# Two gated attention layers with routed expert feed-forward blocks

A Trainium2 kernel in raw Bass, and a series of changes to it. Each change is traced through the code, then its result is given.

`attention0` walks 16 batches of 8 head groups in a software pipeline: in each step the tensor, vector, scalar and GPSIMD engines work on groups that lie a fixed number of steps back, and `live` opens and closes the pipeline at the two ends. The tensor engine projects, transposes, scores and weighs into eight PSUM tensors. The scalar engine evacuates several of them and takes the exponentials, the vector engine does statistics, normalisation, rounding and the residual, and GPSIMD computes the scales, the keys and the fourth head's softmax division. Group n uses slot 0 or 1 of many SBUF buffers, one of four slots of `qn` and one of eight of `kv`. Nothing but counting semaphores orders the engines: a producer raises its semaphore once per group or batch (twice per batch for the two passes of statistics on `x`), and a consumer waits for n + 1, or through `reach` for the count that frees a slot.

## The inputs

The reference program's inputs, by name, type and shape:

~~~text
x: float32 [16, 128, 256]
ctx_2048: float32 [16, 128, 256]
mask_BxS2_bf1: bool [16, 128]
g_xattn: float32 [2]
g_ffn: float32 [2]
L0_xattn_ln_w: float32 [256]
L0_xattn_ln_b: float32 [256]
L0_xattn_wq: float32 [2048, 256]
L0_xattn_wq_scale: float32 []
L0_xattn_q_in_scale: float32 [256]
L0_xattn_wqx: float32 [2048, 256]
L0_xattn_wqx_scale: float32 []
L0_xattn_qx_in_scale: float32 [256]
L0_xattn_wk: float32 [1024, 256]
L0_xattn_wk_scale: float32 []
L0_xattn_k_in_scale: float32 [256]
L0_xattn_wv: float32 [1024, 256]
L0_xattn_wv_scale: float32 []
L0_xattn_v_in_scale: float32 [256]
L0_xattn_w_kv_x: float32 [2048, 256]
L0_xattn_qln_w: float32 [128]
L0_xattn_qln_b: float32 [128]
L0_xattn_kln_w: float32 [128]
L0_xattn_kln_b: float32 [128]
L0_xattn_qxln_w: float32 [128]
L0_xattn_qxln_b: float32 [128]
L0_xattn_kxln_w: float32 [128]
L0_xattn_kxln_b: float32 [128]
L0_xattn_wproj: float32 [256, 4096]
L0_xattn_proj_w_scale: float32 []
L0_xattn_proj_in_scale: float32 []
L0_xattn_proj_smooth: float32 [4096]
L0_ffn_gate_w: float32 [16, 256]
L0_ffn_expert_gate_up: float32 [16, 352, 256]
L0_ffn_expert_down: float32 [16, 256, 176]
L0_ffn_shared_gate_up: float32 [1408, 256]
L0_ffn_shared_down: float32 [256, 704]
L0_ffn_shared_gate_vec: float32 [1, 256]
L1_xattn_Wq: float32 [256, 256]
L1_xattn_Wk: float32 [256, 64]
L1_xattn_Wv: float32 [256, 64]
L1_xattn_Wo: float32 [256, 256]
L1_ffn_gate_w: float32 [8, 256]
L1_ffn_w1: float32 [8, 256, 176]
L1_ffn_w2: float32 [8, 176, 256]
L1_ffn_w3: float32 [8, 256, 176]
L1_ffn_sw1: float32 [256, 176]
L1_ffn_sw2: float32 [176, 256]
L1_ffn_sw3: float32 [256, 176]
~~~

## The kernel

This version passes the check below. Parts that the changes do not touch are left out, as marked.

~~~python
from contextlib import ExitStack
import concourse.bass as bass
from concourse import mybir
F32, BF16, F16 = mybir.dt.float32, mybir.dt.bfloat16, mybir.dt.float16
U16, U8 = mybir.dt.uint16, mybir.dt.uint8
ALU = mybir.AluOpType
ACT = mybir.ActivationFunctionType
AX = mybir.AxisListType.X
P = 128
B, S, D = 16, 128, 256
KT = D // P
G, HPG, DH = 8, 2, 128
NT0, NT1 = 28, 13
E0, K0, E1, K1 = 16, 4, 8, 2
ROUTED_SCALE = 2.5
H1, G1, DH1 = 16, 4, 16
CH = 4
NC = B // CH
EPS = 1e-5
FP8_MAX = 448.0
QS = 2.0 ** -8
WS = 2.0 ** 6
ROUND = 1.5 * 2.0 ** 30
VEC = {}
# ... lines 25 to 27 left out
NVEC = sum(n for _, n in VEC.values())
def reach(eng, sem, value):
    if not isinstance(value, int) or value > 0:
        eng.wait_ge(sem, value)
# ... lines 32 to 35 left out
class Memory:
    def __init__(self, nc, ctx):
        self.nc, self.ctx, self.sems = nc, ctx, []
    def sb(self, name, shape, dt):
        return self.ctx.enter_context(self.nc.sbuf_tensor(name, shape, dt))
    def ps(self, name, shape, dt):
        return self.ctx.enter_context(self.nc.psum_tensor(name, shape, dt))
    def sem(self, name):
        self.sems.append(self.ctx.enter_context(self.nc.semaphore(name)))
        return self.sems[-1]
# ... lines 46 to 51 left out
def split_weights(nc, mem, tag, chunks, extra_sync=None, extra_vector=None, extra_pool=None):
    RING = 4
# ... lines 54 to 118 left out
def attention0(nc, mem, r):
    SCALE = float(DH) ** -0.5
    w4, wkv, wproj, ctxp, x, ident, vec = r["w4"], r["wkvx"], r["wproj"], r["ctx"], r["x"], r["ident"], r["vecs"]
    with ExitStack() as ctx:
        m = Memory(nc, ctx)
# ... lines 124 to 127 left out
        xh = m.sb("xh", [P, D], F32)
        xh2 = m.sb("xh2", [P, D], F32)
        xl = m.sb("xl", [P, KT, S], F32)
        xscaled = m.sb("xscaled", [P, 4, KT, S], BF16)
        xclip = m.sb("xclip", [P, 4, KT, S], F16)
        xq = m.sb("xq", [P, 4, KT, S], F16)
        st = m.sb("st", [P, 6, 6], F32)
        mv = m.sb("mv", [P, 2, 6, 2], F32)
        ve = m.sb("ve", [P, 6], F32)
        negmean = m.sb("negmean", [P, 2], F32)
        rs = m.sb("rs", [P, 2, 6], F32)
        nb = m.sb("nb", [P, 2, 2], F32)
        qn = m.sb("qn", [P, 4, 4, DH], F32)
        kv = m.sb("kv", [P, 8, 4, DH], F32)
        qT = m.sb("qT", [P, 2, 4, S], F32)
        kT = m.sb("kT", [P, 2, 2, S], F32)
        top = m.sb("top", [P, 4], F32)
        ntop = m.sb("ntop", [P, 2, 4], F32)
        prob = m.sb("prob", [P, 2, 4, S], F32)
        total = m.sb("total", [P, 2, 4], F32)
        rtotal = m.sb("rtotal", [P, 4], F32)
        pT = m.sb("pT", [P, 2, 4, S], F32)
        oscaled = m.sb("oscaled", [P, 4, S], BF16)
        oclip = m.sb("oclip", [P, 4, S], F16)
        catq = m.sb("catq", [P, 2, 4, S], F16)
        bq = m.ps("bq", [P, 4, DH], F32)
        bk = m.ps("bk", [P, 4, DH], F32)
        bqT = m.ps("bqT", [P, 4, S], F32)
        bkT = m.ps("bkT", [P, 4, S], F32)
        bS = m.ps("bS", [P, 4, S], F32)
        bP = m.ps("bP", [P, 4, S], F32)
        bO = m.ps("bO", [P, 4, S], F32)
        bY = m.ps("bY", [P, 2, D], F32)
        q_projected, k_projected = m.sem("q_projected"), m.sem("k_projected")
        stats_taken, moments_ready, scales_ready = m.sem("stats_taken"), m.sem("moments_ready"), m.sem("scales_ready")
        ve_ready, rs_ready, negmean_ready = m.sem("ve_ready"), m.sem("rs_ready"), m.sem("negmean_ready")
        q_taken, k_taken = m.sem("q_taken"), m.sem("k_taken")
        q_normed, k_normed = m.sem("q_normed"), m.sem("k_normed")
        q_turned, k_turned = m.sem("q_turned"), m.sem("k_turned")
        qT_ready, kT_ready = m.sem("qT_ready"), m.sem("kT_ready")
        scored, top_found, ntop_ready = m.sem("scored"), m.sem("top_found"), m.sem("ntop_ready")
# ... lines 169 to 177 left out
        def n_of(b, off):
            return b * G + off
        def pipeline(eng, step):
            for g in range(G):
                step(0, g, lambda lag, g=g: g >= lag, True)
            with eng.Fori(1, B - 1) as b:
                for g in range(G):
                    step(b, g, lambda lag: True, True)
            for g in range(G):
                step(B - 1, g, lambda lag: True, False)
            for g in range(7):
                step(B, g, lambda lag, g=g: g < lag, False)
        ctx_block = ExitStack()
        block = ctx_block.enter_context(nc.Block())
        @block.tensor
        def _(pe):
            def turn_x(b):
                reach(pe, xl_ready, b)
                pe.wait_ge(xh2_ready, b + 1)
                for k in range(KT):
                    done = nc.tensor.transpose(bY[:, 1, k * P:(k + 1) * P], xh2[:, k * P:(k + 1) * P], ident)
                done.then_inc(x_turned, 1)
            def turn_qk(b, off):
                n, t = n_of(b, off), off % 2
                reach(pe, qT_ready, n)
                pe.wait_ge(q_normed, n + 1)
                for h in range(4):
                    done = nc.tensor.transpose(bqT[:, h, :], qn[:, off % 4, h, :], ident)
                done.then_inc(q_turned, 1)
                reach(pe, kT_ready, n)
                pe.wait_ge(k_normed, n + 1)
                for j in range(2):
                    done = nc.tensor.transpose(bkT[:, j, :], kv[:, off % 8, 2 * j, :], ident)
                done.then_inc(k_turned, 1)
            def project(b, g):
                n = n_of(b, g)
                if g == 0:
                    pe.wait_ge(xq_ready, b + 1)
                reach(pe, q_taken, n)
                for j in range(2):
                    for a in range(KT * 2):
                        k, part = a // 2, a % 2
                        done = nc.tensor.matmul(bq[:, 2 * j:2 * j + 2, :].rearrange("p a b -> p (a b)"),
                                                xq[:, j, k, :], w4[j][part][:, k, g * 256:(g + 1) * 256],
                                                start=(a == 0), stop=(a == 3))
                done.then_inc(q_projected, 1)
                reach(pe, k_taken, n)
                for j in range(2, 4):
                    for a in range(KT * 2):
                        k, part = a // 2, a % 2
                        nc.tensor.matmul(bk[:, j - 2, :], xq[:, j, k, :],
                                         w4[j][part][:, k, g * 128:(g + 1) * 128],
                                         start=(a == 0), stop=(a == 3))
                pairs = [(k, cp, wp) for k in range(KT) for cp, wp in ((0, 0), (0, 1), (1, 0))]
                for a, (k, cp, wp) in enumerate(pairs):
                    done = nc.tensor.matmul(bk[:, 2:4, :].rearrange("p a b -> p (a b)"), ctxp[cp][:, k, b, :],
                                            wkv[wp][:, k, g * 256:(g + 1) * 256],
                                            start=(a == 0), stop=(a == len(pairs) - 1))
                done.then_inc(k_projected, 1)
            def score(b, off):
                n, t = n_of(b, off), off % 2
                reach(pe, exp_done, n)
                pe.wait_ge(qT_ready, n + 1)
                pe.wait_ge(kT_ready, n + 1)
                for h in range(4):
                    done = nc.tensor.matmul(bS[:, h, :], qT[:, t, h, :], kT[:, t, h // HPG, :], start=True, stop=True)
                done.then_inc(scored, 1)
            def turn_p(b, off):
                n, t = n_of(b, off), off % 2
                reach(pe, pT_ready, n)
                pe.wait_ge(p_normed, n + 1)
                pe.wait_ge(p_last_normed, n + 1)
                for h in range(4):
                    done = nc.tensor.transpose(bP[:, h, :], prob[:, t, h, :], ident)
                done.then_inc(p_turned, 1)
            def weigh_v(b, off):
                n, t = n_of(b, off), off % 2
                reach(pe, o_taken, n)
                pe.wait_ge(pT_ready, n + 1)
                for j in range(2):
                    done = nc.tensor.matmul(bO[:, 2 * j:2 * j + 2, :].rearrange("p a b -> p (a b)"),
                                            kv[:, off % 8, 2 * j + 1, :],
                                            pT[:, t, 2 * j:2 * j + 2, :].rearrange("p a b -> p (a b)"),
                                            start=True, stop=True)
                done.then_inc(o_ready, 1)
            def project_out(b, off, more):
                n, t, g = n_of(b, off), off % 2, off % G
                pe.wait_ge(cat_ready, n + 1)
                if g == 0:
                    reach(pe, y_added, b)
                    if more:
                        pe.wait_ge(xl_ready, b + 2)
                for h in range(4):
                    for part in range(2):
                        done = nc.tensor.matmul(bY[:, 0, :], catq[:, t, h, :], wproj[part][:, g, h, :],
                                                start=(g == 0 and h == 0 and part == 0),
                                                stop=(g == G - 1 and h == 3 and part == 1))
                done.then_inc(projected, 1)
            def step(b, g, live, more):
                if live(4):
                    score(b, g - 4)
                if live(6):
                    weigh_v(b, g - 6)
                if live(7):
                    project_out(b, g - 7, more)
                if more and g == 6:
                    turn_x(b + 1)
                if live(0):
                    project(b, g)
                if live(5):
                    turn_p(b, g - 5)
                if live(2):
                    turn_qk(b, g - 2)
            turn_x(0)
            pipeline(pe, step)
        @block.vector
        def _(dve):
            def v(name, i):
                return vec[:, VEC[name][0] + i:VEC[name][0] + i + 1]
            def x_first_stats(b):
                nc.vector.bn_stats(xst[:, 0, :], x[:, b, :]).then_inc(x_stats, 1)
                dve.wait_ge(x_stats, b * 2 + 1)
                dve.sem_inc(waited, 1)
                nc.vector.bn_aggr(xmv[:, 0, :], xst[:, 0, :]).then_inc(x_moments, 1)
            def x_first_norm(b):
                dve.wait_ge(x_rs, b * 2 + 1)
                nc.vector.tensor_scalar(xh[:], x[:, b, :], xmv[:, 0, 0:1], xrs[:, 0, :],
                                        ALU.subtract, ALU.mult).then_inc(xh_ready, 1)
                dve.wait_ge(xh_ready, b + 1)
                nc.vector.bn_stats(xst[:, 1, :], xh[:]).then_inc(x_stats, 1)
                dve.wait_ge(x_stats, b * 2 + 2)
                dve.sem_inc(waited, 1)
                nc.vector.bn_aggr(xmv[:, 1, :], xst[:, 1, :]).then_inc(x_moments, 1)
            def x_second_norm(b):
                dve.wait_ge(x_rs, b * 2 + 2)
                nc.vector.tensor_scalar(xh2[:], xh[:], xmv[:, 1, 0:1], xrs[:, 1, :],
                                        ALU.subtract, ALU.mult).then_inc(xh2_ready, 1)
            def take_x(b):
                reach(dve, x_scaled, b)
                dve.wait_ge(x_turned, b + 1)
                for k in range(KT):
                    done = nc.vector.tensor_scalar(xl[:, k, :], bY[:, 1, k * P:(k + 1) * P], v("ln_w", k), v("ln_b", k),
                                                   ALU.mult, ALU.add)
                done.then_inc(xl_ready, 1)
            def x_clip(b):
                reach(dve, xq_ready, b)
                dve.wait_ge(x_scaled, b + 1)
                nc.vector.tensor_scalar(xclip[:], xscaled[:], FP8_MAX * QS, -FP8_MAX * QS,
                                        ALU.min, ALU.max).then_inc(x_clipped, 1)
            def x_round(b):
                reach(dve, k_projected, n_of(b, 0))
                dve.wait_ge(x_clipped, b + 1)
                nc.vector.tensor_scalar(xq[:].bitcast(U16), xclip[:].bitcast(U16), ROUND, -ROUND,
                                        ALU.add, ALU.add).then_inc(xq_ready, 1)
            def q_stats(b, off):
                n, t = n_of(b, off), off % 2
                reach(dve, moments_ready, n)
                dve.wait_ge(q_taken, n + 1)
                for h in range(4):
                    nc.vector.bn_stats(st[:, h, :], qn[:, off % 4, h, :])
            def k_stats(b, off):
                n = n_of(b, off)
                dve.wait_ge(k_taken, n + 1)
                nc.vector.bn_stats(st[:, 4, :], kv[:, off % 8, 0, :])
                nc.vector.bn_stats(st[:, 5, :], kv[:, off % 8, 2, :]).then_inc(stats_taken, 1)
            def moments(b, off):
                n, t = n_of(b, off), off % 2
                dve.wait_ge(stats_taken, n + 1)
                dve.sem_inc(waited, 1)
                for h in range(6):
                    done = nc.vector.bn_aggr(mv[:, t, h, :], st[:, h, :])
                done.then_inc(moments_ready, 1)
            def norm_q(b, off):
                n, t = n_of(b, off), off % 2
                dve.wait_ge(rs_ready, n + 1)
                for h in range(4):
                    done = nc.vector.tensor_scalar(qn[:, off % 4, h, :], qn[:, off % 4, h, :], mv[:, t, h, 0:1],
                                                   rs[:, t, h:h + 1], ALU.subtract, ALU.mult)
                done.then_inc(q_normed, 1)
            def invert_total(b, off):
                n, t = n_of(b, off), off % 2
                reach(dve, p_normed, n)
                reach(dve, p_last_normed, n)
                dve.wait_ge(exp_done, n + 1)
                nc.vector.reciprocal(rtotal[:], total[:, t, :]).then_inc(rtotal_ready, 1)
            def norm_p(b, off):
                n, t = n_of(b, off), off % 2
                dve.wait_ge(rtotal_ready, n + 1)
                for h in range(3):
                    done = nc.vector.tensor_scalar(prob[:, t, h, :], prob[:, t, h, :], rtotal[:, h:h + 1], None, ALU.mult)
                done.then_inc(p_normed, 1)
            def find_top(b, off):
                n, t = n_of(b, off), off % 2
                reach(dve, ntop_ready, n)
                dve.wait_ge(scored, n + 1)
                nc.vector.tensor_reduce(top[:], bS[:], AX, ALU.max).then_inc(top_found, 1)
            def negate_top(b, off):
                n, t = n_of(b, off), off % 2
                dve.wait_ge(top_found, n + 1)
                nc.vector.tensor_scalar(ntop[:, t, :], top[:], -SCALE, None, ALU.mult).then_inc(ntop_ready, 1)
            def smooth_out(b, off):
                n, g = n_of(b, off), off % G
                reach(dve, o_clipped, n)
                dve.wait_ge(o_ready, n + 1)
                smooth = r["rsmooth"][:, 4 * g:4 * g + 4].unsqueeze(2).broadcast_to([P, 4, S])
                nc.vector.tensor_tensor(oscaled[:], bO[:], smooth, ALU.mult).then_inc(o_taken, 1)
            def clip_out(b, off):
                n = n_of(b, off)
                reach(dve, cat_ready, n)
                dve.wait_ge(o_taken, n + 1)
                nc.vector.tensor_scalar(oclip[:], oscaled[:], FP8_MAX * QS, -FP8_MAX * QS,
                                        ALU.min, ALU.max).then_inc(o_clipped, 1)
            def round_out(b, off):
                n, t = n_of(b, off), off % 2
                reach(dve, projected, n - 1)
                dve.wait_ge(o_clipped, n + 1)
                nc.vector.tensor_scalar(catq[:, t].bitcast(U16), oclip[:].bitcast(U16), ROUND, -ROUND,
                                        ALU.add, ALU.add).then_inc(cat_ready, 1)
            def add_y(b):
                dve.wait_ge(projected, n_of(b, G))
                nc.vector.scalar_tensor_tensor(out=x[:, b, :], in0=bY[:, 0, :], scalar=r["gate"][:, 0:1],
                                               in1=x[:, b, :], op0=ALU.mult, op1=ALU.add).then_inc(y_added, 1)
            def step(b, g, live, more):
                if live(5):
                    invert_total(b, g - 5)
                if live(7):
                    round_out(b, g - 7)
                if live(0) and g == 0:
                    x_round(b)
                if live(5):
                    norm_p(b, g - 5)
                if live(4):
                    find_top(b, g - 4)
                if live(2):
                    norm_q(b, g - 2)
                if live(4):
                    negate_top(b, g - 4)
                if live(1):
                    q_stats(b, g - 1)
                if more and g == 6:
                    take_x(b + 1)
                if live(7) and g == 6:
                    add_y(b - 1)
                if live(1):
                    k_stats(b, g - 1)
                if more and g == 2:
                    x_first_stats(b + 1)
                if live(6):
                    smooth_out(b, g - 6)
                if live(1):
                    moments(b, g - 1)
                if more and g == 3:
                    x_first_norm(b + 1)
                if more and g == 4:
                    x_second_norm(b + 1)
                if live(6):
                    clip_out(b, g - 6)
                if more and g == 7:
                    x_clip(b + 1)
            x_first_stats(0)
            x_first_norm(0)
            x_second_norm(0)
            take_x(0)
            x_clip(0)
            pipeline(dve, step)
        @block.gpsimd
        def _(pool):
            def x_scales(b, i):
                pool.wait_ge(x_moments, b * 2 + i + 1)
                nc.gpsimd.tensor_tensor(xve[:, i, :], xmv[:, i, 1:2], r["eps"][:, 0:1], ALU.add).then_inc(x_ve, 1)
                pool.wait_ge(x_ve, b * 2 + i + 1)
                nc.gpsimd.tensor_tensor(xrs[:, i, :], xve[:, i, :], r["half"][:, 0:1], ALU.pow).then_inc(x_rs, 1)
            def scales(b, off):
                n, t = n_of(b, off), off % 2
                pool.wait_ge(moments_ready, n + 1)
                nc.gpsimd.tensor_tensor(ve[:], mv[:, t, :, 1], r["eps"][:, 0:6], ALU.add).then_inc(ve_ready, 1)
                nc.gpsimd.tensor_scalar(negmean[:], mv[:, t, 4:6, 0], -1.0, None, ALU.mult).then_inc(negmean_ready, 1)
                pool.wait_ge(ve_ready, n + 1)
                nc.gpsimd.tensor_tensor(rs[:, t, :], ve[:], r["half"][:, 0:6], ALU.pow).then_inc(rs_ready, 1)
                pool.wait_ge(negmean_ready, n + 1)
                pool.wait_ge(rs_ready, n + 1)
                nc.gpsimd.tensor_tensor(nb[:, t, :], negmean[:], rs[:, t, 4:6], ALU.mult).then_inc(scales_ready, 1)
                pool.wait_ge(scales_ready, n + 1)
                pool.sem_inc(pool_waited, 1)
                for j in range(2):
                    key = kv[:, off % 8, 2 * j, :]
                    done = nc.gpsimd.tensor_scalar(key, key, rs[:, t, 4 + j:5 + j], nb[:, t, j:j + 1], ALU.mult, ALU.add)
                done.then_inc(k_normed, 1)
            def norm_p_last(b, off):
                n, t = n_of(b, off), off % 2
                pool.wait_ge(rtotal_ready, n + 1)
                pool.sem_inc(pool_waited, 1)
                nc.gpsimd.tensor_scalar(prob[:, t, 3, :], prob[:, t, 3, :], rtotal[:, 3:4], None,
                                        ALU.mult).then_inc(p_last_normed, 1)
            def step(b, g, live, more):
                if live(5):
                    norm_p_last(b, g - 5)
                if live(1):
                    scales(b, g - 1)
                if more and g == 2:
                    x_scales(b + 1, 0)
                if more and g == 3:
                    x_scales(b + 1, 1)
            x_scales(0, 0)
            x_scales(0, 1)
            pipeline(pool, step)
        @block.scalar
        def _(act):
            def v(name, i):
                return vec[:, VEC[name][0] + i:VEC[name][0] + i + 1]
            def x_scale(b):
                reach(act, x_clipped, b)
                act.wait_ge(xl_ready, b + 1)
                for j in range(4):
                    for k in range(KT):
                        done = nc.scalar.activation(xscaled[:, j, k, :], xl[:, k, :], ACT.Copy,
                                                    scale=r["rin"][:, 2 * j + k:2 * j + k + 1])
                done.then_inc(x_scaled, 1)
            def take_qk(b, off):
                n, t = n_of(b, off), off % 2
                reach(act, scored, n - 1)
                act.wait_ge(q_turned, n + 1)
                for j, name in enumerate(("qln", "qxln")):
                    done = nc.scalar.activation(qT[:, t, 2 * j:2 * j + 2, :], bqT[:, 2 * j:2 * j + 2, :], ACT.Identity,
                                                bias=v(name, 1), scale=v(name, 0))
                done.then_inc(qT_ready, 1)
                act.wait_ge(k_turned, n + 1)
                for j, name in enumerate(("kln", "kxln")):
                    done = nc.scalar.activation(kT[:, t, j, :], bkT[:, j, :], ACT.Identity,
                                                bias=v(name, 1), scale=v(name, 0))
                done.then_inc(kT_ready, 1)
            def take_pT(b, off):
                n, t = n_of(b, off), off % 2
                reach(act, o_ready, n - 1)
                act.wait_ge(p_turned, n + 1)
                nc.scalar.copy(pT[:, t], bP[:]).then_inc(pT_ready, 1)
            def take_raw(b, g):
                n, t = n_of(b, g), g % 2
                reach(act, q_turned, n - 3)
                act.wait_ge(q_projected, n + 1)
                nc.scalar.copy(qn[:, g % 4], bq[:]).then_inc(q_taken, 1)
                reach(act, o_ready, n - 7)
                act.wait_ge(k_projected, n + 1)
                nc.scalar.copy(kv[:, g % 8], bk[:]).then_inc(k_taken, 1)
            def exponents(b, off):
                n, t = n_of(b, off), off % 2
                reach(act, p_turned, n - 1)
                act.wait_ge(ntop_ready, n + 1)
                for h in range(4):
                    done = nc.scalar.activation(prob[:, t, h, :], bS[:, h, :], ACT.Exp, bias=ntop[:, t, h:h + 1],
                                                scale=SCALE, accum_out=total[:, t, h:h + 1])
                done.then_inc(exp_done, 1)
            def step(b, g, live, more):
                if live(4):
                    exponents(b, g - 4)
                if live(5):
                    take_pT(b, g - 5)
                if live(0):
                    take_raw(b, g)
                if live(2):
                    take_qk(b, g - 2)
                if more and g == 6:
                    x_scale(b + 1)
            x_scale(0)
            pipeline(act, step)
        ctx_block.close()
        m.clear_sems(r['spent'])
def normalise(nc, r, tag, route=None, chunks=(), load_more=None):
    x, xT, ident = r["x"], r["xT"], r["ident"]
    RING, STAGE, EARLY = 4, 1024, 6
    of_pool = [q for q in range(len(chunks)) if q % 5 == 0 and q > 0]
    of_dve = [q for q in range(len(chunks)) if q not in of_pool]
    with ExitStack() as ctx:
# ... lines 551 to 557 left out
        def staged(q):
# ... lines 559 to 562 left out
            return stage[k % RING][:, 0:n], loaded[k % RING], 16 * (k // RING + 1)
        st = m.sb(f"{tag}_st", [P, B, 6], F32)
        mv = m.sb(f"{tag}_mv", [P, B, 2], F32)
        ve = m.sb(f"{tag}_ve", [P, B], F32)
        rs = m.sb(f"{tag}_rs", [P, B], F32)
        xn = m.sb(f"{tag}_xn", [P, 2, 2, D], F32)
        bx = [m.ps(f"{tag}_bx{i}", [P, KT, 2, S], F32) for i in range(2)]
        stats, moments, ve_ready, rs_ready = (m.sem(f"{tag}_{n}") for n in ("stats", "moments", "ve", "rs"))
        normed, turned, high_ready, low_ready = (m.sem(f"{tag}_{n}") for n in ("normed", "turned", "high", "low"))
        PAIRS = B // 2
        if route:
            E, K, NE = route["experts"], route["picks"], route["columns"]
            NL = route["logits"]
            W = E + 8 - K
# ... lines 577 to 584 left out
            total = m.sb(f"{tag}_total", [P, 3, B], F32)
            score = m.sb(f"{tag}_score", [P, B, W], F32)
            best = m.sb(f"{tag}_best", [P, B, 8], F32)
            rest = m.sb(f"{tag}_rest", [P, B, W], F32)
# ... lines 589 to 614 left out
        def _(pool):
            pool.wait_ge(moments, 1)
            nc.gpsimd.tensor_tensor(ve[:], mv[:, :, 1], r["eps16"][:], ALU.add).then_inc(ve_ready, 1)
            pool.wait_ge(ve_ready, 1)
            nc.gpsimd.tensor_tensor(rs[:], ve[:], r["half"][:, 0:16], ALU.pow).then_inc(rs_ready, 1)
            for i, q in enumerate(of_pool):
# ... lines 621 to 625 left out
                nc.gpsimd.tensor_tensor(chunks[q][2], w, chunks[q][1], ALU.subtract).then_inc(pool_low, 1)
        @block.tensor
        def _(pe):
            def turn(n, u):
                reach(pe, low_ready, n - 1)
                pe.wait_ge(normed, n + 1)
                for j in range(2):
                    for k in range(KT):
                        done = nc.tensor.transpose(bx[u][:, k, j, :], xn[:, u, j, k * P:(k + 1) * P], ident)
                done.then_inc(turned, 1)
            def logits(n, u):
# ... lines 637 to 642 left out
                for q in range(2):
                    for j, (k, a, c) in enumerate(terms):
                        done = nc.tensor.matmul(bl[u][:, q, :], xT[a][:, k, n * 2 + q, :], gw[c][:, k, :],
                                                start=(j == 0), stop=(j == len(terms) - 1))
                done.then_inc(logits_ready, 1)
# ... lines 648 to 650 left out
            if route:
                pe.wait_ge(cw_ready, 1)
                for b in range(B):
                    done = nc.tensor.transpose(bc[b // 8][:, b % 8, :], parts[:, b].rearrange("p a e -> p (a e)"),
                                               r["ident16"])
                done.then_inc(cw_turned, 1)
# ... lines 657 to 684 left out
        def _(dve):
# ... lines 686 to 691 left out
            with dve.Fori(0, B // 4) as i:
                for u in range(4):
                    done = nc.vector.bn_stats(st[:, i * 4 + u, :], x[:, i * 4 + u, :])
                done.then_inc(stats, 1)
            dve.wait_ge(stats, B // 4)
            for b in range(B):
                done = nc.vector.bn_aggr(mv[:, b, :], st[:, b, :])
            done.then_inc(moments, 1)
            for q in of_dve:
                if q < EARLY:
                    split_low(q)
            dve.wait_ge(rs_ready, 1)
            def norm(n, u):
                reach(dve, turned, n - 1)
                for j in range(2):
                    b = n * 2 + j
                    done = nc.vector.tensor_scalar(xn[:, u, j, :], x[:, b, :], mv[:, b, 0:1], rs[:, b].unsqueeze(1),
                                                   ALU.subtract, ALU.mult)
                done.then_inc(normed, 1)
# ... lines 711 to 727 left out
            dve.wait_ge(logits_taken, PAIRS)
            nc.vector.memset(score[:], -1.0)
            if route["softmax"]:
                then(nc.vector.tensor_reduce(top[:], logit[:, :, 0:E], AX, ALU.max))
# ... lines 732 to 736 left out
                then(nc.vector.reciprocal(total[:, 1, :], total[:, 0, :]))
                nc.vector.tensor_tensor(score[:, :, 0:E], ex[:, :, 0:E], over(total[:, 1, :], E), ALU.mult)
                then(nc.vector.tensor_scalar(den[:, :, E:NL], ex[:, :, E:NL], 1.0, None, ALU.add))
                then(nc.vector.reciprocal(cw[:, :, E:NL], den[:, :, E:NL]))
            else:
# ... lines 742 to 744 left out
                then(nc.vector.tensor_scalar(den[:], ex[:], 1.0, None, ALU.add))
                then(nc.vector.reciprocal(score[:, :, 0:E], den[:]))
            for b in range(B):
                done = nc.vector.max(best[:, b, :], score[:, b, 0:E])
# ... lines 749 to 769 left out
def feed_forward(nc, r, tag, NT, route, gu, down, gate, out=None, behind=None):
    x, xT, cwT, sel = r["x"], r["xT"], route["cwT"], route["sel"]
    with ExitStack() as ctx:
# ... lines 773 to 787 left out
        LAG = 2
# ... lines 789 to 883 left out
def attention1(nc, r, w_next, split_next):
    x, xT, ctxp, ident = r["x"], r["xT"], r["ctx"], r["ident"]
    wq, wk, wv, wo = r["wq1"], r["wk1"], r["wv1"], r["wo1"]
    SCALE = float(DH1) ** -0.5
    NCH = G1
    PIECE = w_next.shape[-1] // B
    assert PIECE * B == w_next.shape[-1]
    with ExitStack() as ctx:
# ... lines 892 to 917 left out
        def pipeline(eng, step):
            def batch(b, u, live_of, more):
                for c in range(NCH):
                    step(b, u, c, live_of(c), more)
            every = lambda c: (lambda lag: True)
            batch(0, 0, lambda c: (lambda lag: c >= lag), True)
            batch(1, 1, lambda c: (lambda lag: c + NCH >= lag), True)
            with eng.Fori(1, B // 2 - 1) as i:
                batch(i * 2, 0, every, True)
                batch(i * 2 + 1, 1, every, True)
            batch(B - 2, 0, every, True)
            batch(B - 1, 1, every, False)
            batch(B, 0, lambda c: (lambda lag: c < lag), False)
            for c in range(3):
                step(B + 1, 1, c, lambda lag, c=c: lag > NCH + c, False)
        def n_of(b, off):
            return b * NCH + off
        @block.tensor
        def _(pe):
# ... lines 937 to 945 left out
            def project_v(b):
# ... lines 947 to 951 left out
                done.then_inc(s["v_projected"], 1)
            def score(b, u, c):
                n = n_of(b, c)
                if c == 0:
                    pe.wait_ge(s["kblock_ready"], b + 1)
                reach(pe, s["sc_ready"], n - 1)
                nc.tensor.matmul(bS[c % 2][:].rearrange("p a b -> p (a b)"), qk[:, u, c // 2, :],
                                 kblock[:, u, c // 2, 4 * (c % 2):4 * (c % 2) + 4, :].rearrange("p a b -> p (a b)"),
                                 start=True, stop=False)
                neg = r["maskneg"][0:1, b, :].unsqueeze(1).broadcast_to([1, 4, S])
                nc.tensor.matmul(bS[c % 2][:], r["ones16"][0:1, :], neg, start=False, stop=True).then_inc(s["scored"], 1)
            def weigh_v(b, u, c):
                n, t, g = n_of(b, c), c % 2, c % NCH
                pe.wait_ge(s["pT_ready"], n + 1)
                if g == 0:
                    reach(pe, s["on_ready"], b)
                for h in range(4):
                    at = (4 * g + h) * DH1
                    done = nc.tensor.matmul(bO[:, at:at + DH1], pT[:, t, h, :],
                                            vv[:, u if c >= 0 else 1 - u, g * DH1:(g + 1) * DH1], start=True, stop=True)
                done.then_inc(s["o_ready"], 1)
            def turn_p(b, c):
                n, t = n_of(b, c), c % 2
                reach(pe, s["pT_ready"], n - 1)
                pe.wait_ge(s["exp_done"], n + 1)
                for h in range(4):
                    done = nc.tensor.transpose(bP[t][:, h, :], prob[:, t, h, :], ident)
                done.then_inc(s["p_turned"], 1)
            def step(b, u, c, live, more):
                if live(0):
                    score(b, u, c)
                if live(3):
                    weigh_v(b, u, c - 3)
                if live(2):
                    turn_p(b, c - 2)
                if more and c == 0:
                    project_qk(b + 1)
                if more and c == 1:
                    project_v(b + 1)
                if live(8) and c == 1:
                    pe.wait_ge(s["oT_ready"], b - 1)
                    for k in range(KT):
                        done = nc.tensor.matmul(bY[:, 1, :], oT[:, k, :], wo[:, k, :], start=(k == 0), stop=(k == KT - 1))
                    done.then_inc(s["y_ready"], 1)
                if live(4) and c == 3:
                    reach(pe, s["y_added"], b - 1)
                    pe.wait_ge(s["on_ready"], b)
                    for k in range(KT):
                        done = nc.tensor.transpose(bY[:, 0, k * P:(k + 1) * P], on[:, k * P:(k + 1) * P], ident)
                    done.then_inc(s["on_turned"], 1)
# ... lines 1002 to 1005 left out
        def _(act):
            def take_qk(b, u):
                reach(act, s["scored"], n_of(b, -NCH))
                act.wait_ge(s["qk_projected"], b + 1)
                nc.scalar.activation(qk[:, u], bqk[:], ACT.Copy, scale=1.0 / WS).then_inc(s["qk_ready"], 1)
            def take_pT(b, c):
                n, t = n_of(b, c), c % 2
                reach(act, s["o_ready"], n - 1)
                act.wait_ge(s["p_turned"], n + 1)
                nc.scalar.copy(pT[:, t], bP[t][:]).then_inc(s["pT_ready"], 1)
            def exponents(b, u, c):
                n, t = n_of(b, c), c % 2
                reach(act, s["p_turned"], n - 1)
                act.wait_ge(s["ntop_ready"], n + 1)
                if c == 0:
                    reach(act, s["rtotal_ready"], b - 1)
                for h in range(4):
                    done = nc.scalar.activation(prob[:, t, h, :], sc[:, t, h, :], ACT.Exp, bias=ntop[:, t, h:h + 1],
                                                accum_out=total[:, u, 4 * c + h:4 * c + h + 1])
                done.then_inc(s["exp_done"], 1)
            def step(b, u, c, live, more):
                if more and c == 1:
                    take_qk(b + 1, 1 - u)
                if live(2):
                    take_pT(b, c - 2)
                if live(0):
                    exponents(b, u, c)
                if live(4) and c == 3:
                    act.wait_ge(s["on_turned"], b)
                    nc.scalar.copy(oT[:].rearrange("p a b -> p (a b)"), bY[:, 0, :]).then_inc(s["oT_ready"], 1)
            take_qk(0, 0)
            pipeline(act, step)
        @block.vector
        def _(dve):
# ... lines 1040 to 1043 left out
            def add_alibi(b, c):
# ... lines 1045 to 1047 left out
                nc.vector.scalar_tensor_tensor(out=sc[:, t], in0=bS[t][:], scalar=SCALE,
                                               in1=r["alibi"][:, 4 * c:4 * c + 4, :],
                                               op0=ALU.mult, op1=ALU.add).then_inc(s["sc_ready"], 1)
            def find_top(b, c):
                n, t = n_of(b, c), c % 2
                dve.wait_ge(s["sc_ready"], n + 1)
                nc.vector.tensor_reduce(top[:], sc[:, t], AX, ALU.max).then_inc(s["top_found"], 1)
                dve.wait_ge(s["top_found"], n + 1)
                nc.vector.tensor_scalar(ntop[:, t, :], top[:], -1.0, None, ALU.mult).then_inc(s["ntop_ready"], 1)
            def divide(b):
# ... lines 1058 to 1060 left out
                nc.vector.tensor_tensor(on[:].rearrange("p (h d) -> p h d", d=DH1),
                                        bO[:, 0:D].rearrange("p (h d) -> p h d", d=DH1),
                                        rtotal[:].unsqueeze(2).broadcast_to([P, H1, DH1]),
                                        ALU.mult).then_inc(s["on_ready"], 1)
            def step(b, u, c, live, more):
                if live(0):
                    add_alibi(b, c)
                if live(4) and c == 1:
                    reach(dve, s["on_ready"], b - 1)
                    dve.wait_ge(s["exp_done"], n_of(b, 0))
                    nc.vector.reciprocal(rtotal[:], total[:, 1 - u, :]).then_inc(s["rtotal_ready"], 1)
                if live(4) and c == 2:
                    divide(b - 1)
                if more and c == 3:
                    take_v(b + 1, 1 - u)
                if live(8) and c == 2:
                    dve.wait_ge(s["y_ready"], b - 1)
                    nc.vector.scalar_tensor_tensor(out=x[:, b - 2, :], in0=bY[:, 1, :], scalar=r["gate"][:, 2:3],
                                                   in1=x[:, b - 2, :], op0=ALU.mult, op1=ALU.add).then_inc(s["y_added"], 1)
                if live(0):
                    find_top(b, c)
# ... lines 1082 to 1115 left out
def program(nc, t, out):
    with ExitStack() as ctx:
# ... lines 1118 to 1131 left out
        def v(name, i=0, n=1):
            return vec[:, VEC[name][0] + i:VEC[name][0] + i + n]
        with ExitStack() as a0:
# ... lines 1135 to 1164 left out
            def load_small(sp):
                sp.dma_start(vec[:], t["vecs"]).then_inc(small, 16)
                sp.dma_start(ident[:], t["ident"]).then_inc(small, 16)
                sp.dma_start(r["headmask"][:], t["headmask"]).then_inc(small, 16)
                sp.dma_start(x[:], t["x"]).then_inc(small, 16)
            def scales(dve, scales_ready):
                dve.wait_ge(small, 64)
                step = [0]
                def then(ins):
                    step[0] += 1
                    ins.then_inc(prep, 1)
                    dve.wait_ge(prep, step[0])
                nc.vector.tensor_copy(ident16[:], ident[:])
                for j in range(4):
                    done = nc.vector.tensor_scalar(inw[:, 2 * j:2 * j + 2], v("in_scale", 2 * j, 2), v("w_scale", j),
                                                   1.0 / QS, ALU.mult, ALU.mult)
                then(done)
                dve.sem_inc(scales_ready, 1)
                then(nc.vector.reciprocal(r["rin"][:], v("in_scale", 0, 8)))
                then(nc.vector.tensor_scalar(r["rin"][:], r["rin"][:], QS, None, ALU.mult))
                then(nc.vector.reciprocal(r["rsmooth"][:], v("smooth", 0, 32)))
                then(nc.vector.tensor_scalar(r["rsmooth"][:], r["rsmooth"][:], QS, None, ALU.mult))
                cross = r["rsmooth"][:].rearrange("p (g s h) -> p g s h", s=2, h=HPG)[:, :, 1, :]
                then(nc.vector.tensor_scalar(cross, cross, 1.0 / WS, None, ALU.mult))
# ... lines 1189 to 1220 left out
        def ffn(mf, tag, NT, weights, gw, NL, E, K, softmax, gate, chunks=(), out=None, behind=None):
            NE = E + 1
# ... lines 1223 to 1231 left out
        def pair(mem, name, shape):
            return [mem.sb(f"{name}_{i}", shape, F16) for i in range(2)]
        def flat2(tile):
            return tile[:].rearrange("p k n -> p (k n)")
# ... lines 1236 to 1265 left out
    def a(name):
        return np.asarray(i[name])
    def rows_in(w, n=None):
        return np.ascontiguousarray(w.reshape(-1, P, w.shape[-1]).transpose(1, 0, 2))
    def cols(v):
        return v.reshape(-1, P).T
    def const(v, n):
        return np.broadcast_to(np.asarray(v, np.float32).reshape(1, n), (P, n))
# ... lines 1274 to 1330 left out
def kernel(**inputs):
# ... lines 1332 to 1336 left out
    t = {n[3:]: nc.dram_tensor(n, v.shape, mybir.dt.from_np(v.dtype), kind="ExternalInput").ap()
         for n, v in arrays.items()}
    out = nc.dram_tensor("out_x", (P, B, D), F32, kind="ExternalOutput").ap()
# ... lines 1340 to 1343 left out
~~~

## The check

Each version is built for the chip and then run in the instruction-level simulator with its race detector on. The run must end, and the outputs must be finite and agree with the reference within bounds. A version can fail by a data race (a PSUM bank conflict among them), a semaphore race, a deadlock, NaN or inf, wrong values, a read of memory that it has not written, or a refusal by the build. The simulator fills memory that was never written with NaN and refuses most reads of bytes that still belong to an earlier tile.

## Change 1, to the kernel above

~~~diff
--- before.py
+++ after.py
@@ -137,7 +137,7 @@
         negmean = m.sb("negmean", [P, 2], F32)
         rs = m.sb("rs", [P, 2, 6], F32)
         nb = m.sb("nb", [P, 2, 2], F32)
-        qn = m.sb("qn", [P, 4, 4, DH], F32)
+        qn = m.sb("qn", [P, 2, 4, DH], F32)
         kv = m.sb("kv", [P, 8, 4, DH], F32)
         qT = m.sb("qT", [P, 2, 4, S], F32)
         kT = m.sb("kT", [P, 2, 2, S], F32)
@@ -202,7 +202,7 @@
                 reach(pe, qT_ready, n)
                 pe.wait_ge(q_normed, n + 1)
                 for h in range(4):
-                    done = nc.tensor.transpose(bqT[:, h, :], qn[:, off % 4, h, :], ident)
+                    done = nc.tensor.transpose(bqT[:, h, :], qn[:, t, h, :], ident)
                 done.then_inc(q_turned, 1)
                 reach(pe, kT_ready, n)
                 pe.wait_ge(k_normed, n + 1)
@@ -254,10 +254,8 @@
                 n, t = n_of(b, off), off % 2
                 reach(pe, o_taken, n)
                 pe.wait_ge(pT_ready, n + 1)
-                for j in range(2):
-                    done = nc.tensor.matmul(bO[:, 2 * j:2 * j + 2, :].rearrange("p a b -> p (a b)"),
-                                            kv[:, off % 8, 2 * j + 1, :],
-                                            pT[:, t, 2 * j:2 * j + 2, :].rearrange("p a b -> p (a b)"),
+                for h in range(4):
+                    done = nc.tensor.matmul(bO[:, h, :], kv[:, off % 8, 2 * (h // HPG) + 1, :], pT[:, t, h, :],
                                             start=True, stop=True)
                 done.then_inc(o_ready, 1)
             def project_out(b, off, more):
@@ -276,18 +274,18 @@
             def step(b, g, live, more):
                 if live(4):
                     score(b, g - 4)
-                if live(6):
-                    weigh_v(b, g - 6)
                 if live(7):
                     project_out(b, g - 7, more)
                 if more and g == 6:
                     turn_x(b + 1)
+                if live(5):
+                    turn_p(b, g - 5)
+                if live(6):
+                    weigh_v(b, g - 6)
+                if live(2):
+                    turn_qk(b, g - 2)
                 if live(0):
                     project(b, g)
-                if live(5):
-                    turn_p(b, g - 5)
-                if live(2):
-                    turn_qk(b, g - 2)
             turn_x(0)
             pipeline(pe, step)
         @block.vector
@@ -334,7 +332,7 @@
                 reach(dve, moments_ready, n)
                 dve.wait_ge(q_taken, n + 1)
                 for h in range(4):
-                    nc.vector.bn_stats(st[:, h, :], qn[:, off % 4, h, :])
+                    nc.vector.bn_stats(st[:, h, :], qn[:, t, h, :])
             def k_stats(b, off):
                 n = n_of(b, off)
                 dve.wait_ge(k_taken, n + 1)
@@ -351,7 +349,7 @@
                 n, t = n_of(b, off), off % 2
                 dve.wait_ge(rs_ready, n + 1)
                 for h in range(4):
-                    done = nc.vector.tensor_scalar(qn[:, off % 4, h, :], qn[:, off % 4, h, :], mv[:, t, h, 0:1],
+                    done = nc.vector.tensor_scalar(qn[:, t, h, :], qn[:, t, h, :], mv[:, t, h, 0:1],
                                                    rs[:, t, h:h + 1], ALU.subtract, ALU.mult)
                 done.then_inc(q_normed, 1)
             def invert_total(b, off):
@@ -400,8 +398,6 @@
             def step(b, g, live, more):
                 if live(5):
                     invert_total(b, g - 5)
-                if live(7):
-                    round_out(b, g - 7)
                 if live(0) and g == 0:
                     x_round(b)
                 if live(5):
@@ -412,6 +408,8 @@
                     norm_q(b, g - 2)
                 if live(4):
                     negate_top(b, g - 4)
+                if more and g == 2:
+                    x_first_stats(b + 1)
                 if live(1):
                     q_stats(b, g - 1)
                 if more and g == 6:
@@ -420,12 +418,10 @@
                     add_y(b - 1)
                 if live(1):
                     k_stats(b, g - 1)
-                if more and g == 2:
-                    x_first_stats(b + 1)
+                if live(1):
+                    moments(b, g - 1)
                 if live(6):
                     smooth_out(b, g - 6)
-                if live(1):
-                    moments(b, g - 1)
                 if more and g == 3:
                     x_first_norm(b + 1)
                 if more and g == 4:
@@ -434,6 +430,8 @@
                     clip_out(b, g - 6)
                 if more and g == 7:
                     x_clip(b + 1)
+                if live(6):
+                    round_out(b, g - 6)
             x_first_stats(0)
             x_first_norm(0)
             x_second_norm(0)
@@ -513,9 +511,9 @@
                 nc.scalar.copy(pT[:, t], bP[:]).then_inc(pT_ready, 1)
             def take_raw(b, g):
                 n, t = n_of(b, g), g % 2
-                reach(act, q_turned, n - 3)
+                reach(act, q_turned, n - 1)
                 act.wait_ge(q_projected, n + 1)
-                nc.scalar.copy(qn[:, g % 4], bq[:]).then_inc(q_taken, 1)
+                nc.scalar.copy(qn[:, t], bq[:]).then_inc(q_taken, 1)
                 reach(act, o_ready, n - 7)
                 act.wait_ge(k_projected, n + 1)
                 nc.scalar.copy(kv[:, g % 8], bk[:]).then_inc(k_taken, 1)
@@ -532,10 +530,10 @@
                     exponents(b, g - 4)
                 if live(5):
                     take_pT(b, g - 5)
+                if live(2):
+                    take_qk(b, g - 2)
                 if live(0):
                     take_raw(b, g)
-                if live(2):
-                    take_qk(b, g - 2)
                 if more and g == 6:
                     x_scale(b + 1)
             x_scale(0)
~~~

The change cuts `qn` from four slots to two, splits each `weigh_v` matmul per head, and reorders the tensor, vector and scalar steps, with `round_out` one step earlier. Two things are to be checked: whether `take_raw` overwrites a `qn` slot only after `turn_qk` has read it, and whether the reordered waits between the engines, `round_out` on `projected` included, form no cycle.

`take_raw` for group n now copies into `qn[:, t]`, which last held group n-2. `q_turned` rises once per group, so `reach(act, q_turned, n - 1)` stands until group n-2 has been transposed. That `turn_qk` waited for `q_normed`, and `norm_q` waited for scales made from `q_stats`. All users of the slot are finished when the copy begins.

In step n the tensor engine runs `turn_qk` for n-2 ahead of `project`. It needs `norm_q` of vector step n, which is preceded by `find_top` for n-4; that needs `score`, the tensor step's first call. The scalar step meets `q_turned` n-1 already in `take_qk`. `round_out` for n-6 waits for `projected` n-7, raised by `project_out` of group n-8 in tensor step n-1, whose `cat_ready` came from vector step n-2. Every wait points to an earlier step or an earlier call.

The four `weigh_v` matmuls share the bank of `bO` in disjoint columns. The Trainium skill's "PSUM — Partial Sum Buffer" states that a starting matmul clears written-bits, not data, so finished heads survive.

Verdict: it passes the check.

Result: the version passed the check.

## Change 2, to the kernel above

~~~diff
--- before.py
+++ after.py
@@ -470,8 +470,8 @@
                 nc.gpsimd.tensor_scalar(prob[:, t, 3, :], prob[:, t, 3, :], rtotal[:, 3:4], None,
                                         ALU.mult).then_inc(p_last_normed, 1)
             def step(b, g, live, more):
-                if live(5):
-                    norm_p_last(b, g - 5)
+                if live(4):
+                    norm_p_last(b, g - 4)
                 if live(1):
                     scales(b, g - 1)
                 if more and g == 2:
~~~

The change makes the GPSIMD step call `norm_p_last` for group `g - 4` instead of `g - 5`, still ahead of `scales`. Two things are to be checked: whether the vector engine can reach `invert_total` and raise `rtotal_ready` without results that GPSIMD produces only after this wait, and whether `norm_p_last` reads `rtotal` and `prob[:, t, 3, :]` while both hold its own group's values.

In step n GPSIMD now waits for `rtotal_ready` n-3 before `scales` for group n-1. `invert_total` for n-4 raises it as the first call of vector step n+1. It needs `exp_done` n-3 from scalar step n, `p_normed` n-4 from vector step n and `p_last_normed` n-4 from GPSIMD step n-1. Vector step n takes `rs_ready` only for n-2, made in GPSIMD step n-1, and tensor step n likewise takes `k_normed` for n-2. The scales of n-1 are first needed by `norm_q` in vector step n+1, behind `invert_total`. `x_first_norm` and `x_second_norm` also stand behind the `invert_total` that releases their `x_scales`. No circle forms.

`rtotal` has one slot. `invert_total` for group m overwrites it only after `p_normed` and `p_last_normed` have reached m, so both readers of group m-1 are through. It waited for `exp_done` m+1, so `prob[:, t, 3, :]` is complete when `norm_p_last` passes `rtotal_ready` m+1. `exponents` for m+2 waits for `p_turned` m+1, and that `turn_p` waited for `p_last_normed` m+1. In the tail, `live(4)` covers offsets -4 to -1, so every group is divided once.

Verdict: it passes the check.

Result: the version passed the check.

## Change 3, to the kernel above

~~~diff
--- before.py
+++ after.py
@@ -274,13 +274,15 @@
                                                 stop=(g == G - 1 and h == 3 and part == 1))
                 done.then_inc(projected, 1)
             def step(b, g, live, more):
+                if live(3):
+                    score(b, g - 3)
                 if live(4):
-                    score(b, g - 4)
+                    turn_p(b, g - 4)
+                if live(2):
+                    turn_qk(b, g - 2)
                 if live(6):
-                    weigh_v(b, g - 6)
-                if live(7):
-                    project_out(b, g - 7, more)
-                if more and g == 6:
+                    project_out(b, g - 6, more)
+                if more and g == 5:
                     turn_x(b + 1)
                 if live(0):
                     project(b, g)
~~~

The change rewrites the head of the tensor step: `score`, `turn_p`, `project_out` and `turn_x` are called one step earlier, a `turn_qk` call is added, the `weigh_v` call is removed, and the calls after `project` stay. Two things are to be checked: whether `q_turned`, `k_turned` and `p_turned` rise once per group, and whether `o_ready` reaches every count that `smooth_out`, `take_pT` and `take_raw` wait for.

The new head calls `turn_qk(b, g - 2)`, and the call after `project` is still there. In step 2 of batch 0 the first call transposes group 0 into `bqT` and raises `q_turned` to 1. `project(0, 2)` follows, then the second call. For n = 0 its `reach(pe, qT_ready, n)` waits for nothing, and `q_normed` is already 1, so it writes `bqT` again.

The scalar engine's step 2 runs `take_raw(0, 2)`, which waits for `k_projected` 3 and so follows `project`. Then `take_qk` asks for `q_turned` 1, which the first call has given, and reads `bqT`. No wait covers the second set of four transposes. `bqT` is 4 x 128 x 4 = 2048 bytes, one bank, and the Trainium skill's "PSUM — Partial Sum Buffer" says that two engines in one bank and quadrant collide without arbitration. This is a data race on `bqT`, harmful on the chip too.

`p_turned` doubles in the same way. With `weigh_v` gone, `o_ready` stays at 0, so `smooth_out` would wait for 1 forever. That wait stands in vector step 6, four steps after the race.

Verdict: it fails with a data race.

Result: the version failed with a data race.

~~~text
PsumBankConflict: PSUM bank conflict (core 0): Activation READ(bqT) and the earlier PE WRITE(bqT) both use PSUM bank 2, partitions 0-31, and nothing orders them: the earlier instruction is PE instruction #78 and engine Activation is only synchronized with PE instructions through #74. Two engines may not access one 2048-byte PSUM bank within the same 32-partition quadrant at the same time, reads included and whether or not their bytes overlap (here partitions 0-127 on PE and 0-127 on Activation): the bank is one single-ported RAM per partition and the hardware does not arbitrate. On trn2 the NEFF runs to completion and NRT reports TRAINIUM_NC_ERROR_TYPE_PSUM_COLLISION (NRT_EXEC_COMPLETED_WITH_ERR, code 1004), a colliding read can return corrupted data and a colliding Activation or DVE write is mostly dropped; measured for every pairing of a PE write, an Activation read or write and a DVE read or write in one block, clean across quadrants and across banks. Order the two with a semaphore wait, or put them on different banks. (neuron-cc's scheduler fences such pairs, in a pass concourse does not run; Tile serializes the accesses to each PSUM bank.)
[cut]
~~~

## Change 4, to the kernel above

~~~diff
--- before.py
+++ after.py
@@ -351,7 +351,7 @@
                 n, t = n_of(b, off), off % 2
                 dve.wait_ge(rs_ready, n + 1)
                 for h in range(4):
-                    done = nc.vector.tensor_scalar(qn[:, off % 4, h, :], qn[:, off % 4, h, :], mv[:, t, h, 0:1],
+                    done = nc.vector.tensor_scalar(qn[:, t, h, :], qn[:, t, h, :], mv[:, t, h, 0:1],
                                                    rs[:, t, h:h + 1], ALU.subtract, ALU.mult)
                 done.then_inc(q_normed, 1)
             def invert_total(b, off):
~~~

The change makes `norm_q` read and write `qn` at slot `t`, which is `off % 2`, instead of `off % 4`; the buffer and its other users are unchanged. Two things are to be checked: whether `norm_q` normalises the slot that `take_raw` filled and `turn_qk` reads for the same group, and whether no other group's access to the slot it writes is left unordered.

`take_raw` writes `qn[:, g % 4]`, `q_stats` reads slot `off % 4`, and `turn_qk` transposes slot `off % 4`. `norm_q` now works on `off % 2`. For groups 0, 1, 4 and 5 of a batch the two indices agree. For groups 2 and 6 it works on slot 0 instead of 2, and for groups 3 and 7 on slot 1 instead of 3. `q_normed` still rises, so `turn_qk` goes on and transposes the raw projection, with neither the mean subtracted nor the scale applied.

For group n with n % 4 equal to 2 or 3, the slot written belongs to n-2. `find_top` just ahead waited for `scored` n-1, and that `score` stands behind the `turn_qk` of n-2. The next writer, `take_raw` for n+2, follows `exponents` for n-2, which waits for `negate_top`, queued behind `norm_q` on the strict-FIFO vector engine. The stray write is ordered and lands on data no longer needed.

No race and no stall arises. Half of the groups in each batch score unnormalised queries, and their softmax weights, and with them `x`, come out as wrong values.

Verdict: it gives wrong values.

Result: the version gave wrong values.

~~~text
output 0 (16, 128, 256): relative error 1.983e-01 (under 2e-2 is asked for); farthest at (12, 69, 220): 11.98531723022461 for -6.301959991455078
~~~

## Change 5, on top of change 1

~~~diff
--- before.py
+++ after.py
@@ -274,16 +274,16 @@
             def step(b, g, live, more):
                 if live(4):
                     score(b, g - 4)
+                if live(5):
+                    turn_p(b, g - 5)
                 if live(7):
                     project_out(b, g - 7, more)
                 if more and g == 6:
                     turn_x(b + 1)
-                if live(5):
-                    turn_p(b, g - 5)
+                if live(2):
+                    turn_qk(b, g - 2)
                 if live(6):
                     weigh_v(b, g - 6)
-                if live(2):
-                    turn_qk(b, g - 2)
                 if live(0):
                     project(b, g)
             turn_x(0)
@@ -396,18 +396,26 @@
                 nc.vector.scalar_tensor_tensor(out=x[:, b, :], in0=bY[:, 0, :], scalar=r["gate"][:, 0:1],
                                                in1=x[:, b, :], op0=ALU.mult, op1=ALU.add).then_inc(y_added, 1)
             def step(b, g, live, more):
-                if live(5):
-                    invert_total(b, g - 5)
+                if live(4):
+                    invert_total(b, g - 4)
                 if live(0) and g == 0:
                     x_round(b)
-                if live(5):
-                    norm_p(b, g - 5)
                 if live(4):
-                    find_top(b, g - 4)
+                    norm_p(b, g - 4)
                 if live(2):
                     norm_q(b, g - 2)
-                if live(4):
-                    negate_top(b, g - 4)
+                if live(3):
+                    find_top(b, g - 3)
+                if more and g == 5:
+                    take_x(b + 1)
+                if live(6) and g == 5:
+                    add_y(b - 1)
+                if live(1):
+                    q_stats(b, g - 1)
+                if live(3):
+                    negate_top(b, g - 3)
+                if live(1):
+                    k_stats(b, g - 1)
                 if more and g == 2:
                     x_first_stats(b + 1)
                 if live(1):
~~~

The change reorders the tensor step, calls `invert_total`, `norm_p`, `find_top` and `negate_top` one step earlier, and inserts `take_x`, `add_y`, `q_stats` and `k_stats` calls ahead of `x_first_stats`. Two things are to be checked: whether the vector engine's earlier waits on `scored` and `projected` close no cycle, and whether `stats_taken`, `xl_ready` and `y_added` rise once per group or batch as their waiters count.

`find_top(b, g - 3)` waits for a `score` that opens the next tensor step; the current one finishes without it. `add_y` at `g == 5` waits for `project_out` of tensor step 6, which now stands behind `turn_p` for group 1. That needs GPSIMD's `norm_p_last` of step 6, behind `scales` for group 4, which waits for `moments` of vector step 5, behind `add_y`. `take_x`, just ahead, hangs on the same `turn_p` through `turn_x`. In batch 0 `live(6)` is false at `g == 5`, so `add_y` is not called, but `take_x` is, and its circle would stop batch 0 there.

The inserted `q_stats` and `k_stats` come on top of the calls that stay further down, so `stats_taken` rises twice per group; the repeated `take_x` and `add_y` double `xl_ready` and `y_added`. At `g == 1` of batch 0 the first `q_stats` writes `st[:, 0, :]`. The second repeats it: its `reach` on `moments_ready` has value 0, `q_taken` is already 1, and only `moments`, still to come, waits for `stats_taken`. Two writes of `st` thus have no semaphore between them, a data race four steps before the circle. Both write equal bytes, so this overlap alone would not harm a chip.

Verdict: it fails with a data race.

Result: the version failed with a data race.

~~~text
RaceCondition: Single-core race (core 0)
WRITE(st) without proper synchronization with prior op WRITE(st) which is DVE instruction #42, but this WRITE is only synchronized with DVE instructions through #41.
Prior Instruction I-1829 : DVE BNStats wait:S[q_taken]>=1 out=[dt.float32@st_set:[[36, 128], [1, 6]]] in=[dt.float32@qn_set:[[1024, 128], [1, 128]]] 
Current Instruction I-1837 : DVE BNStats wait:S[q_taken]>=1 out=[dt.float32@st_set:[[36, 128], [1, 6]]] in=[dt.float32@qn_set:[[1024, 128], [1, 128]]] 
~~~
